# A change to a kernel

A Trainium2 kernel in raw Bass. Each change is traced through the code before it is run; then its result is given, and at the end why.

## The inputs

The reference program's inputs, by name, type and shape:

~~~text
L0_attn_x: float32 [4, 512, 128]
L0_attn_Wq: float32 [128, 128]
L0_attn_bq: float32 [128]
L0_attn_Wk: float32 [128, 128]
L0_attn_bk: float32 [128]
L0_attn_Wv: float32 [128, 128]
L0_attn_bv: float32 [128]
L0_ffn_W_enc: float32 [128, 256]
L0_ffn_b_enc: float32 [256]
L0_ffn_W_s2c: float32 [256, 64]
L0_ffn_b_s2c: float32 [64]
L0_ffn_Wr: float32 [64, 8]
L0_ffn_br: float32 [8]
L0_ffn_W1: float32 [8, 64, 128]
L0_ffn_b1: float32 [8, 128]
L0_ffn_W2: float32 [8, 128, 64]
L0_ffn_b2: float32 [8, 64]
L0_ffn_W_c2s: float32 [64, 256]
L0_ffn_b_c2s: float32 [256]
L0_ffn_W_dec: float32 [256, 128]
L0_ffn_b_dec: float32 [128]
L0_ffn_ln_g: float32 [128]
L0_ffn_ln_b: float32 [128]
~~~

## The kernel

This version passes the check below. Parts that the changes do not touch are left out, as marked.

~~~python
from contextlib import ExitStack
import concourse.bass as bass
from concourse import mybir
ALU = mybir.AluOpType
ACT = mybir.ActivationFunctionType
AX_X = mybir.AxisListType.X
F32 = mybir.dt.float32
BF16 = mybir.dt.bfloat16
# ... lines 9 to 15 stand in the diff
    W_enc, b_enc, W_s2c, b_s2c, Wr, br, W1, b1, W2, b2,
    W_c2s, b_c2s, W_dec, b_dec, ln_g, ln_b,
    out,
):
    B, S, D = x.shape
    H = W_enc.shape[1]
    M = W_s2c.shape[1]
    E = Wr.shape[1]
    EH = W1.shape[2]
    T = S // P
    TH = T // 2
    SH = S // 2
    HC = H // P
    assert D == P and EH == P and M == 64 and E == 8 and T * D == 512 and HC == 2
    SCALE = float(D) ** -0.5
# ... lines 31 to 33 left out
    x_dram = x.rearrange("b (p t) d -> b p t d", t=T)
    out_dram = out.rearrange("b (p t) d -> b p t d", t=T)
    gates_dram = [nc.dram_tensor(f"gates{b}", [E, S], F32) for b in range(B)]
    with ExitStack() as ctx:
        def sb(name, shape, dt=F32):
            return ctx.enter_context(nc.sbuf_tensor(name, shape, dt))
        def psum(name, shape):
            return ctx.enter_context(nc.psum_tensor(name, shape, F32))
        def sem(name):
            return ctx.enter_context(nc.semaphore(name))
        ident = sb("ident", [P, P])
        ones = sb("ones", [P, P])
        ones_bf = sb("ones_bf", [P, P], BF16)
        expert_no = sb("expert_no", [P, E])
        minus_half = sb("minus_half", [P, T])
# ... lines 49 to 55 stand in the diff
        wv_stats = sb("wv_stats", [P, 6])
        wv_mean = sb("wv_mean", [P, 2])
# ... lines 58 to 64 left out
        w_s2c = sb("w_s2c", [P, HC, M])
        b_cont = sb("b_cont", [P, 1])
# ... lines 67 to 86 left out
        x_in = sb("x_in", [P, B, T, D])
        x_mid = sb("x_mid", [P, B, T, D])
        x_out = sb("x_out", [P, B, T, D])
        xn = sb("xn", [P, 2, T, D])
        xnT = sb("xnT", [P, 2, S])
        yT = sb("yT", [P, 2, S])
# ... lines 93 to 102 left out
        cont = sb("cont", [P, 2, SH])
# ... lines 104 to 123 left out
        zn = sb("zn", [P, 2, T, D])
        LN_X, LN_ATT, LN_MID, LN_DEC, LN_Z = range(5)
        HALVES = [(0, TH), (TH, T)]
        def parts(n, b):
            if n in (LN_ATT, LN_MID):
                return HALVES
            if n == LN_X:
                return HALVES if b < 2 else [(0, T)]
            return HALVES if b == B - 1 else [(0, T)]
        def parts_done(n, b, i):
            return sum(len(parts(n, k)) for k in range(b)) + i + 1
        stats = sb("stats", [P, 5, 2, T, 6])
        mean_var = sb("mean_var", [P, 5, 2, T, 2])
# ... lines 137 to 142 stand in the diff
        ps_t = psum("ps_t", [P, S])
# ... lines 144 to 149 stand in the diff
            return (ps_c if b == 0 else ps_o)[:, c]
        def logit_banks(b):
            return ps_c if b == 0 else ps_o
        def hidden_banks(b, e):
            banks = ps_s if e // 2 % 2 == 0 else ps_o if b == B - 1 else ps_c
            return banks[:, :, e % 2 * SH:(e % 2 + 1) * SH]
        def gates_bank(b):
            return ps_a if b == B - 1 else ps_c[:, 1]
        def token_halves(ap):
            return ap.rearrange("p (h s) -> p h s", h=2)
        def decoded(b, t):
            if b == B - 1 and t >= TH:
                return ps_a[:, t * P:(t + 1) * P]
            return (ps_t if b == B - 1 else ps_c[:, 0])[:, t * P:(t + 1) * P]
        d_x = [sem(f"d_x{b}") for b in range(B)]
        d_qk = sem("d_qk")
        d_wv = sem("d_wv")
        d_rows = sem("d_rows")
        d_enc = sem("d_enc")
        d_s2c = sem("d_s2c")
# ... lines 170 to 181 left out
        g_ones = sem("g_ones")
        g_s2c = sem("g_s2c")
# ... lines 184 to 189 stand in the diff
        pe_bias = sem("pe_bias")
        pe_bcont = sem("pe_bcont")
        pe_bdec = sem("pe_bdec")
        pe_b2 = sem("pe_b2")
        pe_xnT = sem("pe_xnT")
        pe_y = sem("pe_y")
# ... lines 196 to 209 left out
        a_xnT = sem("a_xnT")
        a_wqk = sem("a_wqk")
        a_wa = sem("a_wa")
        a_y = sem("a_y")
        a_v = sem("a_v")
        a_exp = sem("a_exp")
        a_pT = sem("a_pT")
# ... lines 217 to 219 left out
        a_cont = sem("a_cont")
        a_e2 = sem("a_e2")
        a_gT = sem("a_gT")
# ... lines 223 to 228 stand in the diff
        v_bias = sem("v_bias")
        v_bias2 = sem("v_bias2")
# ... lines 231 to 237 left out
        v_xn = sem("v_xn")
# ... lines 239 to 245 left out
        v_diff = sem("v_diff")
        v_gate = sem("v_gate")
# ... lines 248 to 261 stand in the diff
            for half in range(2):
                sp.dma_start(bias_rows[R_S2C:R_S2C + 1, half * M:(half + 1) * M], row(b_s2c)).then_inc(d_rows, 16)
            sp.dma_start(x_in[:, 1], x_dram[1]).then_inc(d_x[1], 16)
            sp.dma_start(w_s2c_raw[:, :, :], W_s2c.rearrange("(c p) m -> p c m", p=P)).then_inc(d_s2c, 16)
            sp.dma_start(w_enc[:, :], W_enc).then_inc(d_enc, 16)
            for half in range(2):
                sp.dma_start(w_r[half * M:(half + 1) * M], Wr).then_inc(d_router, 16)
            sp.dma_start(br_all[:, :], br.partition_broadcast(P)).then_inc(d_router, 16)
            sp.dma_start(w2[:, :, :], W2.rearrange("e h m -> h e m")).then_inc(d_w2, 16)
            sp.dma_start(b2_rows[:, :], b2).then_inc(d_w2, 16)
            sp.dma_start(w_dec_raw[:, :, :], W_dec.rearrange("(c p) d -> p c d", p=P)).then_inc(d_dec, 16)
            sp.dma_start(b_dec_row[:, :], row(b_dec)).then_inc(d_dec, 16)
            for half in range(2):
                sp.dma_start(w1[half * M:(half + 1) * M], W1.rearrange("e m h -> m e h")).then_inc(d_w1, 16)
            sp.dma_start(x_in[:, 2], x_dram[2]).then_inc(d_x[2], 16)
            for half in range(2):
                sp.dma_start(w_c2s[half * M:(half + 1) * M], W_c2s).then_inc(d_c2s, 16)
            sp.dma_start(g_all[:, :], ln_g.partition_broadcast(P)).then_inc(d_ln, 16)
            sp.dma_start(b_all[:, :], ln_b.partition_broadcast(P)).then_inc(d_ln, 16)
# ... lines 281 to 287 stand in the diff
                sp.dma_start(gates_dram[b].ap(), gateT[0:E, b % 2]).then_inc(d_gate_out, 16)
                sp.wait_ge(d_gate_out, 16 * (b + 1))
                if b >= 2:
                    sp.wait_ge(v_gated, E * (b - 1))
                for j in range(4):
                    two = slice(2 * j, 2 * j + 2)
                    sp.dma_start(gate_all[:, b % 2, two],
# ... lines 295 to 303 left out
        def _(pool):
# ... lines 305 to 311 left out
            nc.gpsimd.affine_select(out=centre[:, :], in_=centre[:, :], compare_op=ALU.not_equal, fill=1.0 - 1.0 / P,
                                    base=0, pattern=[[-1, P]], channel_multiplier=1).then_inc(g_centre, 1)
            nc.gpsimd.memset(inv_row[:, :], 1.0 / P).then_inc(g_centre, 1)
            nc.gpsimd.memset(ones[:, :], 1.0).then_inc(g_ones, 1)
            def inverse_std(n, b, i):
                t0, t1 = parts(n, b)[i]
# ... lines 318 to 323 stand in the diff
            nc.gpsimd.memset(ones_bf[:, :], 1.0).then_inc(g_ones, 1)
            for h in range(2):
                inverse_std(LN_X, 1, h)
            pool.wait_ge(d_s2c, 16)
            nc.gpsimd.tensor_scalar(w_s2c[:, :, :], w_s2c_raw[:, :, :], 0.5, None, ALU.mult).then_inc(g_s2c, 1)
# ... lines 329 to 331 left out
            for e in range(E):
                nc.gpsimd.memset(expert_no[:, e:e + 1], float(e)).then_inc(g_const, 1)
            nc.gpsimd.memset(gateT[:, :, :], 0.0).then_inc(g_zero_rows, 1)
            for h in range(2):
                inverse_std(LN_ATT, 0, h)
                inverse_std(LN_MID, 0, h)
            inverse_std(LN_X, 2, 0)
            for h in range(2):
# ... lines 340 to 377 stand in the diff
                                     ACT.Identity).then_inc(a_v, 1)
            def exps(b, t):
                act.wait_ge(v_max, T * b + t + 1)
                nc.scalar.activation(probs[:, b % 2, t], ps_s[:, t % 2], ACT.Exp, bias=neg_max[:, b % 2, t:t + 1],
                                     accum_out=prob_sum[:, b % 2, t:t + 1]).then_inc(a_exp, 1)
            def pT_out(b, t):
                act.wait_ge(pe_pT, T * b + t + 1)
                nc.scalar.activation(probsT[:, b % 2, t], ps_t[:, :].rearrange("p (k q) -> p k q", k=T),
                                     ACT.Identity).then_inc(a_pT, 1)
# ... lines 387 to 391 left out
            def hT_out(b):
                act.wait_ge(pe_hT, b + 1)
                nc.scalar.activation(hT[:, b % 2], ps_a[:, :], ACT.Identity).then_inc(a_hT, 1)
            def spike(b, c):
                act.wait_ge(pe_enc, HC * b + c + 1)
                nc.scalar.activation(spikes[:, b % 2, c], enc_bank(b, c), ACT.Tanh,
                                     bias=bias_half[:, c:c + 1], scale=0.5).then_inc(a_enc, 1)
            def cont_out(b):
# ... lines 400 to 406 stand in the diff
            def gate_out(b):
                act.wait_ge(pe_gT, b + 1)
                if b == 0:
                    act.wait_ge(g_zero_rows, 4)
                if b >= 2:
                    act.wait_ge(d_gate_out, 16 * (b - 1))
                nc.scalar.activation(gateT[0:E, b % 2], gates_bank(b)[0:E], ACT.Identity).then_inc(a_gT, 1)
            def moe_out(b):
                act.wait_ge(pe_moe, b + 1)
                nc.scalar.activation(moeT[:, b % 2], ps_t[:, 0:SH], ACT.Identity).then_inc(a_moe, 1)
            def spike2(b, c):
                act.wait_ge(pe_c2s, b + 1)
                nc.scalar.activation(spikes2[:, b % 2, c].rearrange("p (h s) -> p h s", h=2),
                                     ps_c[:, :, c * SH:(c + 1) * SH], ACT.Tanh,
                                     bias=bias_half[:, HC + c:HC + c + 1], scale=0.5).then_inc(a_c2s, 1)
            def spike2_last(h, c):
                b = B - 1
                act.wait_ge(pe_c2s, b + 1)
                nc.scalar.activation(spikes2[:, b % 2, c, h * SH:(h + 1) * SH], ps_c[:, h, c * SH:(c + 1) * SH],
                                     ACT.Tanh, bias=bias_half[:, HC + c:HC + c + 1], scale=0.5).then_inc(a_c2s, 1)
            def dec_square(b, i):
                if b == B - 1:
                    act.wait_ge(pe_dec, parts_done(LN_DEC, b, i))
                else:
                    act.wait_ge(v_z1, parts_done(LN_DEC, b, i))
# ... lines 432 to 441 stand in the diff
            xnT_out(0)
            y_out(0)
# ... lines 444 to 476 left out
            for b in range(2):
# ... lines 478 to 485 left out
                if b >= 1:
# ... lines 487 to 498 stand in the diff
                if more:
# ... lines 500 to 502 left out
                    values_out(m + 1)
# ... lines 504 to 522 stand in the diff
            dec_square(2, 0)
            moe_out(3)
            for h in range(2):
                for c in range(HC):
# ... lines 527 to 579 stand in the diff
                    pe.wait_ge(a_exp, T * b + t - 1)
                nc.tensor.matmul(ps_s[:, t % 2], yT[:, b % 2, t * P:(t + 1) * P], xnT[:, b % 2],
                                 start=True, stop=True).then_inc(pe_s, 1)
            def turn_probs(b, t):
# ... lines 584 to 589 stand in the diff
                    mm = nc.tensor.transpose(ps_t[:, k * P:(k + 1) * P], probs[:, b % 2, t, k * P:(k + 1) * P],
                                             ident[:, :])
                mm.then_inc(pe_pT, 1)
            def attend(b, t):
                pe.wait_ge(a_pT, T * b + t + 1)
                if t == 0:
                    pe.wait_ge(a_v, b + 1)
                if b >= 1 and t % TH == 0:
                    pe.wait_ge(v_mid, T * (b - 1) + t + TH)
                if b == B - 1 and t == 0:
                    pe.wait_ge(v_logit, B - 2)
                for k in range(T):
                    mm = nc.tensor.matmul(attn_out(t), probsT[:, b % 2, t, k], v[:, b % 2, k],
# ... lines 603 to 605 left out
            def turn_h(b):
# ... lines 607 to 611 left out
                for t in range(T):
                    mm = nc.tensor.transpose(ps_a[:, t * P:(t + 1) * P], hn[:, b % 2, t], ident[:, :])
                mm.then_inc(pe_hT, 1)
            def encode(b, c):
                pe.wait_ge(a_hT, b + 1)
                if c == 0:
# ... lines 618 to 621 left out
                    elif b < B - 1:
# ... lines 623 to 625 left out
                nc.tensor.matmul(enc_bank(b, c), w_enc[:, c * P:(c + 1) * P], hT[:, b % 2],
# ... lines 627 to 637 stand in the diff
            def route(b):
                pe.wait_ge(a_cont, b + 1)
                if b == 0:
                    pe.wait_ge(d_router, 48)
                for u in range(TH):
                    for h in range(2):
                        half = slice(h * M, (h + 1) * M)
                        mm = nc.tensor.matmul(logit_banks(b)[:, h, u * E:(u + 1) * E],
                                              cont[half, b % 2, u * P:(u + 1) * P], w_r[half, :], start=True, stop=True)
                mm.then_inc(pe_logit, 1)
            def turn_gates(b):
                pe.wait_ge(v_gate, 9 * (b + 1))
                for t in range(T):
                    mm = nc.tensor.transpose(gates_bank(b)[0:E, t * P:(t + 1) * P], gate[:, b % 2, t], ident[:, :])
                mm.then_inc(pe_gT, 1)
            def hidden_pair(b, p):
                if p == 0:
                    if b == 0:
                        pe.wait_ge(d_w1, 32)
                    elif b >= 2:
                        pe.wait_ge(v_gated, E * (b - 1) + 6)
                if p == 1:
                    if b == B - 1:
                        pe.wait_ge(v_logit, B)
                    else:
                        pe.wait_ge(a_gT, b + 1)
                        if b >= 1:
                            pe.wait_ge(v_z1, b)
                            pe.wait_ge(a_dec_square, T * b)
                if p >= 2:
                    pe.wait_ge(v_gated, E * b + 2 * (p - 1))
                for e in range(2 * p, 2 * p + 2):
                    for h in range(2):
                        half = slice(h * M, (h + 1) * M)
                        mm = nc.tensor.matmul(hidden_banks(b, e)[:, h], w1[half, e], cont[half, b % 2],
                                              start=True, stop=True)
                mm.then_inc(pe_h, 1)
# ... lines 675 to 686 left out
            def expert_out(b, e):
                pe.wait_ge(v_gated, E * b + e + 1)
                for h in range(2):
                    mm = nc.tensor.matmul(ps_t[h * M:(h + 1) * M, 0:SH], w2[:, e], gated[:, e, h * SH:(h + 1) * SH],
# ... lines 691 to 693 left out
            def to_spikes(b):
# ... lines 695 to 700 left out
                for c in range(HC):
                    for h in range(2):
                        half = slice(h * M, (h + 1) * M)
                        mm = nc.tensor.matmul(ps_c[:, h, c * SH:(c + 1) * SH], w_c2s[half, c * P:(c + 1) * P],
                                              moeT[half, b % 2], start=True, stop=True)
                mm.then_inc(pe_c2s, 1)
            def decode(b, t):
                if b == 0 and t == 0:
                    pe.wait_ge(v_bdec, 7)
                if b < B - 1 and t == 0:
                    pe.wait_ge(a_c2s, HC * (b + 1))
                nc.tensor.matmul(decoded(b, t), ones_bf[:, :], b_dec_stack[:, :], start=True, stop=False)
                for c in range(HC):
                    mm = nc.tensor.matmul(decoded(b, t), spikes2[:, b % 2, c, t * P:(t + 1) * P], w_dec[:, c],
                                          start=False, stop=(c == HC - 1))
# ... lines 716 to 723 stand in the diff
            scores(0, 0)
            scores(0, 1)
            project_v(0)
            pe.wait_ge(d_rows, 16 * 5)
            nc.tensor.transpose(ps_c[:, 0, 0:ROWS], bias_rows[:, :], ident[0:ROWS, 0:ROWS]).then_inc(pe_bias, 1)
# ... lines 729 to 738 left out
            for h in range(2):
                for c in range(HC):
                    mm = nc.tensor.matmul(ps_c[h * M:(h + 1) * M, 1, 0:1], w_s2c[:, c], ones[:, 0:1],
# ... lines 742 to 764 left out
            for e in range(E):
                mm = nc.tensor.matmul(ps_c[0:E, 1, 0:M], b1_diag[:, e], w2[:, e], start=(e == 0), stop=(e == E - 1))
            mm.then_inc(pe_b2, 1)
# ... lines 768 to 773 left out
            turn_x(2)
# ... lines 775 to 783 stand in the diff
                turn_probs(m, 0)
                scores(m, 2)
                if b >= 1:
                    decode(b - 1, 0)
# ... lines 788 to 793 stand in the diff
                    decode(b - 1, 3)
                attend(m, 1)
# ... lines 796 to 802 stand in the diff
                    project_y(m + 1)
                attend(m, 3)
                hidden_pair(b, 0)
                hidden_pair(b, 1)
                if more:
                    project_v(m + 1)
# ... lines 809 to 825 left out
                to_cont(n)
# ... lines 827 to 838 stand in the diff
            expert_biases(2)
# ... lines 840 to 849 stand in the diff
            expert_out(2, 6)
            expert_out(2, 7)
# ... lines 852 to 865 stand in the diff
            for h in range(2):
                pe.wait_ge(a_c2s, HC * (B - 1) + HC * (h + 1))
                for t in range(*HALVES[h]):
                    decode(B - 1, t)
        @block.vector
        def _(dve):
            def statistics(n, b, i, source):
                t0, t1 = parts(n, b)[i]
# ... lines 874 to 876 left out
                for t in range(t0, t1):
                    dve.wait_ge(v_stats[n], T * b + t + 1)
                    nc.vector.bn_aggr(mean_var[:, n, b % 2, t], stats[:, n, b % 2, t]).then_inc(v_mv[n], 1)
                dve.wait_ge(v_mv[n], T * b + t1)
                nc.vector.tensor_scalar(var_eps[:, n, b % 2, part], mean_var[:, n, b % 2, part, 1], EPS, None,
                                        ALU.add).then_inc(v_veps[n], 1)
            def normed(n, b, i, source, result, done):
                t0, t1 = parts(n, b)[i]
                dve.wait_ge(g_rstd[n], parts_done(n, b, i))
                for t in range(t0, t1):
                    nc.vector.tensor_scalar(result(t), source(t), mean_var[:, n, b % 2, t, 0:1], inv(n, b, t),
                                            ALU.subtract, ALU.mult).then_inc(done, 1)
# ... lines 889 to 896 stand in the diff
                    normed(LN_X, b, i, lambda t: x_in[:, b, t], lambda t: xn[:, b % 2, t], v_xn)
            def row_max(b, t):
                dve.wait_ge(pe_s, T * b + t + 1)
                nc.vector.tensor_reduce(neg_max[:, b % 2, t:t + 1], ps_s[:, t % 2], AX_X, ALU.max,
                                        negate=True).then_inc(v_max, 1)
            def attn_var(b, h):
                dve.wait_ge(a_exp, T * b + TH * (h + 1))
# ... lines 904 to 920 left out
            def router_top(b):
                i = b % 2
                dve.wait_ge(pe_logit, b + 1)
                if b == 0:
                    dve.wait_ge(d_router, 48)
                nc.vector.tensor_tensor(logits[:, i].rearrange("p (r u) e -> p r u e", r=2),
                                        logit_banks(b)[:, :, 0:2 * E].rearrange("p r (u e) -> p r u e", u=2),
                                        br_all[:, :].unsqueeze(1).unsqueeze(1).to_broadcast([P, 2, 2, E]),
                                        ALU.add).then_inc(v_logit, 1)
                dve.wait_ge(v_logit, b + 1)
                for t in range(T):
                    nc.vector.max(top[:, i, t], logits[:, i, t]).then_inc(v_top, 1)
                dve.wait_ge(v_top, T * (b + 1))
                nc.vector.tensor_tensor(top_diff[:, i], top[:, i, :, 1], top[:, i, :, 0],
                                        ALU.subtract).then_inc(v_diff, 1)
                for t in range(T):
                    nc.vector.max_index(top_no[:, i, t], top[:, i, t], logits[:, i, t]).then_inc(v_topno, 1)
# ... lines 938 to 960 left out
            def gate_hidden(b, e):
                dve.wait_ge(pe_h, E // 2 * b + e // 2 + 1)
                dve.wait_ge(d_gate_in[b % 2][e // 2], 16 * (b // 2 + 1))
                if e == 0 and b >= 1:
                    dve.wait_ge(pe_moe, b)
                nc.vector.scalar_tensor_tensor(token_halves(gated[:, e]), hidden_banks(b, e), b1_minus[:, e:e + 1],
                                               token_halves(gate_all[:, b % 2, e]),
                                               ALU.max, ALU.mult).then_inc(v_gated, 1)
            def dec_scale(b, i):
                t0, t1 = parts(LN_DEC, b)[i]
                if b == B - 1:
                    dve.wait_ge(a_dec_square, T * b + t1)
                else:
                    dve.wait_ge(pe_dec, parts_done(LN_DEC, b, i))
                if b == 0:
                    dve.wait_ge(d_ln, 32)
                bank = (ps_a if b == B - 1 and i else ps_t)[:, :] if b == B - 1 else ps_c[:, 0]
                nc.vector.tensor_tensor(z1[:, b % 2, t0:t1], bank[:, t0 * P:t1 * P].rearrange("p (t d) -> p t d", d=D),
                                        g_all[:, :].unsqueeze(1).to_broadcast([P, t1 - t0, D]),
                                        ALU.mult).then_inc(v_z1, 1)
            def dec_var(b, i):
                t0, t1 = parts(LN_DEC, b)[i]
                dve.wait_ge(a_dec_square, T * b + t1)
                nc.vector.tensor_scalar(var_eps[:, LN_DEC, b % 2, t0:t1], dec_square_sum[:, b % 2, t0:t1], 1.0 / D, EPS,
                                        ALU.mult, ALU.add).then_inc(v_veps[LN_DEC], 1)
            def z_stats(b, i):
                dve.wait_ge(g_rstd[LN_DEC], parts_done(LN_DEC, b, i))
                dve.wait_ge(v_z1, parts_done(LN_DEC, b, i))
                t0, t1 = parts(LN_Z, b)[i]
                for t in range(t0, t1):
                    nc.vector.scalar_tensor_tensor(z[:, b % 2, t], z1[:, b % 2, t], inv(LN_DEC, b, t), b_all[:, :],
# ... lines 992 to 1013 stand in the diff
            x_norm(1)
            dve.wait_ge(pe_bias, 1)
            nc.vector.tensor_copy(bias_cols[:, :], ps_c[:, 0, 0:ROWS]).then_inc(v_bias, 1)
            dve.wait_ge(v_bias, 1)
            nc.vector.tensor_scalar(bias_half[:, 0:HC], bias_cols[:, R_ENC:R_ENC + HC], 0.5, None,
                                    ALU.mult).then_inc(v_bias2, 1)
            nc.vector.tensor_scalar(bias_half[:, HC:2 * HC], bias_cols[:, R_C2S:R_C2S + HC], 0.5, None,
                                    ALU.mult).then_inc(v_bias2, 1)
# ... lines 1022 to 1045 left out
            nc.vector.tensor_scalar(b1_minus[:, :], bias_cols[:, R_B1:R_B1 + E], -1.0, None, ALU.mult).then_inc(v_b1, 1)
# ... lines 1047 to 1049 left out
            row_max(1, 2)
            mid_norm(0, 0)
            mid_stats(0, 1)
            row_max(1, 3)
# ... lines 1054 to 1065 stand in the diff
            dve.wait_ge(v_bdec, 2)
            nc.vector.tensor_tensor(b_dec_rest[:, :], b_dec_sum[:, :], b_dec_hi[:, :], ALU.subtract).then_inc(v_bdec, 1)
# ... lines 1068 to 1072 left out
            nc.vector.tensor_tensor(b_dec_stack[64:65], b_dec_rest[64:65], b_dec_mid[64:65], ALU.subtract).then_inc(
                v_bdec, 1)
            attn_var(1, 1)
# ... lines 1076 to 1086 stand in the diff
                if b >= 1:
                    router_top(b)
                row_max(m, 2)
                if b >= 1:
                    router_gates(b)
                row_max(m, 3)
                if b >= 1:
                    dec_scale(b - 1, 0)
                attn_var(m, 0)
                if b >= 1:
                    dec_var(b - 1, 0)
                mid_stats(m, 0)
# ... lines 1099 to 1104 stand in the diff
                mid_stats(m, 1)
                gate_hidden(b, 2)
                gate_hidden(b, 3)
# ... lines 1108 to 1156 stand in the diff
        "L0_ffn_ln_g", "L0_ffn_ln_b"]
def kernel(**inputs):
# ... lines 1159 to 1173 left out
~~~

## The check

Each version is built for the chip and then run in the instruction-level simulator with its race detector on. The run must end, and the outputs must be finite and agree with the reference within bounds. A version can fail by a data race, a semaphore race, a deadlock, NaN or inf, wrong values, a read of memory that it has not written, or a refusal by the build. The simulator fills memory that was never written with NaN and refuses most reads of bytes that still belong to an earlier tile.

## Change 1, to the kernel above

~~~diff
--- before.py
+++ after.py
@@ -9,7 +9,7 @@
 U32 = mybir.dt.uint32
 P = 128
 EPS = 1e-5
-WARM_UP = 13
+WARM_UP = 9
 def attention_moe_block(
     nc: bass.Bass,
     x, Wq, bq, Wk, bk, Wv, bv,
@@ -49,7 +49,8 @@
         centre = sb("centre", [P, P])
         inv_row = sb("inv_row", [1, P])
         w_qkv = sb("w_qkv", [P, 3, D])
-        b_qkv = sb("b_qkv", [1, 3, D])
+        b_qk = sb("b_qk", [P, 2])
+        bv_row = sb("bv_row", [1, D])
         w_qkT = sb("w_qkT", [P, 2, D])
         w_a = sb("w_a", [P, D])
         wv = sb("wv", [P, D])
@@ -137,6 +138,8 @@
         eps_term = sb("eps_term", [P, 2, T])
         var_eps = sb("var_eps", [P, 5, 2, T])
         rstd = sb("rstd", [P, 5, 2, T])
+        minus_mean = sb("minus_mean", [P, 2, T])
+        mean_rstd = sb("mean_rstd", [P, 2, T])
         warm = sb("warm", [P, 1])
         zeros = sb("zeros", [P, 4 * P], BF16)
         ps_s = psum("ps_s", [P, 2, S])
@@ -144,6 +147,12 @@
         ps_a = psum("ps_a", [P, S])
         ps_o = psum("ps_o", [P, 2, S])
         ps_c = psum("ps_c", [P, 2, S])
+        def xnT_halves(b):
+            return [(ps_a, 0, S)] if b else [(ps_a, 0, SH), (ps_t, SH, S)]
+        def y_halves(b):
+            return [(ps_a, 0, S)] if b else [(ps_o[:, 0], 0, SH), (ps_o[:, 1], SH, S)]
+        def cont_bank(b):
+            return ps_a if b else ps_t
         def attn_out(t):
             return ps_o[:, t // TH, t % TH * P:(t % TH + 1) * P]
         def enc_bank(b, c):
@@ -184,6 +193,8 @@
         g_zero_rows = sem("g_zero_rows")
         g_warm = sem("g_warm")
         g_rstd = [sem(f"g_rstd{n}") for n in range(5)]
+        g_mean = sem("g_mean")
+        g_out = sem("g_out")
         pe_wqk = sem("pe_wqk")
         pe_wa = sem("pe_wa")
         pe_wv = sem("pe_wv")
@@ -223,6 +234,7 @@
         a_moe = sem("a_moe")
         a_c2s = sem("a_c2s")
         a_dec_square = sem("a_dec_square")
+        a_zn = sem("a_zn")
         v_zeros = sem("v_zeros")
         v_wv = sem("v_wv")
         v_wdec = sem("v_wdec")
@@ -248,14 +260,16 @@
         v_gated = sem("v_gated")
         v_z1 = sem("v_z1")
         v_z = sem("v_z")
-        v_zn = sem("v_zn")
+        v_mean = sem("v_mean")
+        v_zc = sem("v_zc")
         v_out = sem("v_out")
         block = ctx.enter_context(nc.Block())
         @block.sync
         def _(sp):
             def row(vec, n=1):
                 return vec.rearrange("(a d) -> a d", a=n)
-            sp.dma_start(x_in[:, 0], x_dram[0]).then_inc(d_x[0], 16)
+            for t0, t1 in HALVES:
+                sp.dma_start(x_in[:, 0, t0:t1], x_dram[0, :, t0:t1]).then_inc(d_x[0], 16)
             sp.dma_start(bias_rows[R_ENC:R_ENC + HC, :], row(b_enc, HC)).then_inc(d_rows, 16)
             sp.dma_start(bias_rows[R_C2S:R_C2S + HC, :], row(b_c2s, HC)).then_inc(d_rows, 16)
             sp.dma_start(bias_rows[R_B1:R_B1 + E, :], b1).then_inc(d_rows, 16)
@@ -281,7 +295,10 @@
             sp.dma_start(x_in[:, 3], x_dram[3]).then_inc(d_x[3], 16)
             def store(b, i):
                 t0, t1 = parts(LN_Z, b)[i]
-                sp.wait_ge(v_out, parts_done(LN_Z, b, i))
+                if b < B - 1:
+                    sp.wait_ge(g_out, b + 1)
+                else:
+                    sp.wait_ge(v_out, t1)
                 sp.dma_start(out_dram[b, :, t0:t1], x_out[:, b, t0:t1]).then_inc(d_out, 16)
             for b in range(B):
                 sp.wait_ge(a_gT, b + 1)
@@ -318,6 +335,14 @@
                 part = (slice(None), n, b % 2, slice(t0, t1))
                 pool.wait_ge(v_veps[n], parts_done(n, b, i))
                 nc.gpsimd.tensor_tensor(rstd[part], var_eps[part], minus_half[:, t0:t1], ALU.pow).then_inc(g_rstd[n], 1)
+            def minus_means(b):
+                pool.wait_ge(g_rstd[LN_Z], b + 1)
+                pool.wait_ge(v_mean, b + 1)
+                nc.gpsimd.tensor_tensor(mean_rstd[:, b % 2], minus_mean[:, b % 2], rstd[:, LN_Z, b % 2],
+                                        ALU.mult).then_inc(g_mean, 1)
+            def z_add(b):
+                pool.wait_ge(a_zn, T * (b + 1))
+                nc.gpsimd.tensor_tensor(x_out[:, b], zn[:, b % 2], x_mid[:, b], ALU.add).then_inc(g_out, 1)
             pool.wait_ge(g_const, 1)
             for h in range(2):
                 inverse_std(LN_X, 0, h)
@@ -340,38 +365,51 @@
                 inverse_std(LN_ATT, 1, h)
                 inverse_std(LN_MID, 1, h)
             inverse_std(LN_X, 3, 0)
-            for b in range(B):
+            for b in range(2):
                 m = b + 2
-                if m < B:
-                    inverse_std(LN_ATT, m, 0)
+                inverse_std(LN_ATT, m, 0)
                 if b >= 1:
                     inverse_std(LN_DEC, b - 1, 0)
-                if m < B:
-                    inverse_std(LN_MID, m, 0)
-                    inverse_std(LN_ATT, m, 1)
+                inverse_std(LN_MID, m, 0)
+                inverse_std(LN_ATT, m, 1)
                 if b >= 1:
                     inverse_std(LN_Z, b - 1, 0)
-                if m < B:
-                    inverse_std(LN_MID, m, 1)
-            for h in range(2):
-                inverse_std(LN_DEC, B - 1, h)
-                inverse_std(LN_Z, B - 1, h)
+                    minus_means(b - 1)
+                inverse_std(LN_MID, m, 1)
+                if b >= 1:
+                    z_add(b - 1)
+            for b in range(1, 3):
+                inverse_std(LN_DEC, b, 0)
+                inverse_std(LN_Z, b, 0)
+                minus_means(b)
+                if b == 1:
+                    z_add(b)
+            inverse_std(LN_DEC, B - 1, 0)
+            inverse_std(LN_DEC, B - 1, 1)
+            inverse_std(LN_Z, B - 1, 0)
+            inverse_std(LN_Z, B - 1, 1)
+            z_add(2)
         @block.scalar
         def _(act):
             def w_out():
                 act.wait_ge(pe_wqk, 1)
-                nc.scalar.activation(w_qkT[:, :, :], ps_c[:, 0, 0:2 * D].rearrange("p (i d) -> p i d", i=2),
-                                     ACT.Identity).then_inc(a_wqk, 1)
+                act.wait_ge(d_qk, 64)
+                for i in range(2):
+                    nc.scalar.activation(w_qkT[:, i], ps_c[:, 0, i * D:(i + 1) * D], ACT.Identity,
+                                         bias=b_qk[:, i:i + 1], scale=float(P)).then_inc(a_wqk, 1)
                 act.wait_ge(pe_wa, 1)
-                nc.scalar.activation(w_a[:, :], ps_c[:, 1, 0:D], ACT.Identity, scale=SCALE).then_inc(a_wa, 1)
+                nc.scalar.activation(w_a[:, :], ps_c[:, 1, 0:D], ACT.Identity, scale=SCALE / P ** 2).then_inc(a_wa, 1)
             def xnT_out(b):
-                act.wait_ge(pe_xnT, b + 1)
-                if b == 0:
-                    act.wait_ge(g_ones, 1)
-                nc.scalar.activation(xnT[:, b % 2], ps_a[:, :], ACT.Identity, bias=ones[:, 0:1]).then_inc(a_xnT, 1)
+                for i, (bank, s0, s1) in enumerate(xnT_halves(b)):
+                    act.wait_ge(pe_xnT, b + i + (b > 0) + 1)
+                    if b == 0:
+                        act.wait_ge(g_ones, 1)
+                    nc.scalar.activation(xnT[:, b % 2, s0:s1], bank[:, s0:s1], ACT.Identity,
+                                         bias=ones[:, 0:1]).then_inc(a_xnT, 1)
             def y_out(b):
-                act.wait_ge(pe_y, b + 1)
-                nc.scalar.activation(yT[:, b % 2], ps_a[:, :], ACT.Identity).then_inc(a_y, 1)
+                for i, (bank, s0, s1) in enumerate(y_halves(b)):
+                    act.wait_ge(pe_y, b + i + (b > 0) + 1)
+                    nc.scalar.activation(yT[:, b % 2, s0:s1], bank[:, s0:s1], ACT.Identity).then_inc(a_y, 1)
             def values_out(b):
                 act.wait_ge(pe_v, b + 1)
                 nc.scalar.activation(v[:, b % 2], (ps_a[:, :] if b else ps_o[:, 1]).rearrange("p (t d) -> p t d", t=T),
@@ -400,7 +438,7 @@
                 act.wait_ge(pe_cont, b + 1)
                 if b == 0:
                     act.wait_ge(v_bcont, 1)
-                nc.scalar.activation(cont[:, b % 2], ps_a[:, 0:SH], ACT.Identity, bias=b_cont[:, :]).then_inc(a_cont, 1)
+                nc.scalar.activation(cont[:, b % 2], cont_bank(b)[:, 0:SH], ACT.Identity, bias=b_cont[:, :]).then_inc(a_cont, 1)
             def second_exp(b):
                 act.wait_ge(v_diff, b + 1)
                 nc.scalar.activation(e2[:, b % 2], top_diff[:, b % 2], ACT.Exp).then_inc(a_e2, 1)
@@ -432,10 +470,18 @@
                 for t in range(*parts(LN_DEC, b)[i]):
                     nc.scalar.activation(dec_squares[:, b % 2, t], decoded(b, t), ACT.Square,
                                          accum_out=dec_square_sum[:, b % 2, t:t + 1]).then_inc(a_dec_square, 1)
-            for i, (weight, bias) in enumerate(((Wq, bq), (Wk, bk), (Wv, bv))):
-                arrived = d_wv if i == 2 else d_qk
-                act.dma_start(w_qkv[:, i], weight).then_inc(arrived, 16)
-                act.dma_start(b_qkv[:, i], bias.rearrange("(a d) -> a d", a=1)).then_inc(arrived, 16)
+            def z_norm(b):
+                act.wait_ge(g_mean, b + 1)
+                act.wait_ge(g_rstd[LN_Z], b + 1)
+                for t in range(T):
+                    nc.scalar.activation(zn[:, b % 2, t], z[:, b % 2, t], ACT.Identity, bias=mean_rstd[:, b % 2, t:t + 1],
+                                         scale=rstd[:, LN_Z, b % 2, t:t + 1]).then_inc(a_zn, 1)
+            for i, weight in enumerate((Wq, Wk)):
+                act.dma_start(w_qkv[:, i], weight).then_inc(d_qk, 16)
+            for i, bias in enumerate((bq, bk)):
+                act.dma_start(b_qk[:, i:i + 1], bias.rearrange("(d a) -> d a", a=1)).then_inc(d_qk, 16)
+            act.dma_start(w_qkv[:, 2], Wv).then_inc(d_wv, 16)
+            act.dma_start(bv_row[:, :], bv.rearrange("(a d) -> a d", a=1)).then_inc(d_wv, 16)
             act.wait_ge(g_warm, 1)
             nc.scalar.activation(warm[:, :], warm[:, :], ACT.Exp).then_inc(a_warm, 1)
             w_out()
@@ -487,12 +533,12 @@
                     second_exp(b)
                 exps(m, 2)
                 pT_out(m, 1)
+                gate_out(b)
                 exps(m, 3)
                 if b >= 1:
                     dec_square(b - 1, 0)
                 pT_out(m, 2)
                 attn_squares(m, 0)
-                gate_out(b)
                 if more:
                     xnT_out(m + 1)
                 pT_out(m, 3)
@@ -504,19 +550,22 @@
                 hT_out(n)
                 spike(n, 0)
                 spike(n, 1)
+                if b >= 1:
+                    z_norm(b - 1)
                 moe_out(b)
                 cont_out(n)
-            hT_out(3)
             for c in range(HC):
                 spike2(1, c)
+            hT_out(3)
             second_exp(2)
+            gate_out(2)
             spike(3, 0)
             spike(3, 1)
-            gate_out(2)
             dec_square(1, 0)
             cont_out(3)
             second_exp(3)
             gate_out(3)
+            z_norm(1)
             moe_out(2)
             for c in range(HC):
                 spike2(2, c)
@@ -527,53 +576,64 @@
                     spike2_last(h, c)
             for h in range(2):
                 dec_square(B - 1, h)
+            z_norm(2)
         @block.tensor
         def _(pe):
             def fold_weights():
                 pe.wait_ge(g_centre, 2)
                 pe.wait_ge(d_qk, 64)
                 for i in range(2):
-                    nc.tensor.matmul(ps_c[:, 0, i * D:(i + 1) * D], w_qkv[:, i], centre[:, :], start=True, stop=False)
-                    mm = nc.tensor.matmul(ps_c[:, 0, i * D:(i + 1) * D], b_qkv[:, i], inv_row[:, :],
-                                          start=False, stop=True)
+                    mm = nc.tensor.matmul(ps_c[:, 0, i * D:(i + 1) * D], w_qkv[:, i], centre[:, :],
+                                          start=True, stop=True)
                 mm.then_inc(pe_wqk, 1)
                 pe.wait_ge(d_wv, 32)
-                nc.tensor.matmul(ps_o[:, 0, 0:D], centre[:, :], w_qkv[:, 2], start=True, stop=False)
-                nc.tensor.matmul(ps_o[:, 0, 0:D], inv_row[:, :], b_qkv[:, 2], start=False, stop=True).then_inc(pe_wv, 1)
-                pe.wait_ge(a_wqk, 1)
+                nc.tensor.matmul(ps_s[:, 1, 0:D], centre[:, :], w_qkv[:, 2], start=True, stop=False)
+                nc.tensor.matmul(ps_s[:, 1, 0:D], inv_row[:, :], bv_row[:, :], start=False, stop=True).then_inc(pe_wv, 1)
+                pe.wait_ge(a_wqk, 2)
                 nc.tensor.matmul(ps_c[:, 1, 0:D], w_qkT[:, 0], w_qkT[:, 1], start=True, stop=True).then_inc(pe_wa, 1)
+            def warm_up(count):
+                for _ in range(count):
+                    nc.tensor.matmul(ps_t[:, :], zeros[:, 0:P], zeros[:, :], start=True, stop=True)
             def turn_x(b):
-                pe.wait_ge(v_xn, T * (b + 1))
                 if b == 0:
                     pe.wait_ge(g_const, 2)
                 elif b == 1:
-                    pe.wait_ge(a_y, 1)
+                    pe.wait_ge(a_y, 2)
                 elif b == 2:
                     pe.wait_ge(a_hT, 1)
                 else:
                     pe.wait_ge(a_v, 3)
-                for t in range(T):
-                    mm = nc.tensor.transpose(ps_a[:, t * P:(t + 1) * P], xn[:, b % 2, t], ident[:, :])
-                mm.then_inc(pe_xnT, 1)
+                for bank, s0, s1 in xnT_halves(b):
+                    for t in range(s0 // P, s1 // P):
+                        pe.wait_ge(v_xn, T * b + t + 1)
+                        mm = nc.tensor.transpose(bank[:, t * P:(t + 1) * P], xn[:, b % 2, t], ident[:, :])
+                    mm.then_inc(pe_xnT, 1)
             def project_y(b):
-                pe.wait_ge(a_xnT, b + 1)
                 if b == 0:
                     pe.wait_ge(a_wa, 1)
-                if b == 2:
-                    pe.wait_ge(a_cont, 1)
-                nc.tensor.matmul(ps_a[:, :], w_a[:, :], xnT[:, b % 2], start=True, stop=True).then_inc(pe_y, 1)
+                for i, (bank, s0, s1) in enumerate(y_halves(b)):
+                    pe.wait_ge(a_xnT, b + i + (b > 0) + 1)
+                    nc.tensor.matmul(bank[:, s0:s1], w_a[:, :], xnT[:, b % 2, s0:s1],
+                                     start=True, stop=True).then_inc(pe_y, 1)
             def project_v(b):
                 if b == 0:
                     pe.wait_ge(v_wv, 3)
+                    pe.wait_ge(a_y, 2)
                 else:
-                    pe.wait_ge(a_y, b + 1)
+                    pe.wait_ge(a_y, b + 2)
                 for t in range(T):
                     mm = nc.tensor.matmul((ps_a if b else ps_o[:, 1])[:, t * P:(t + 1) * P],
                                           xnT[:, b % 2, t * P:(t + 1) * P], wv[:, :], start=True, stop=True)
                 mm.then_inc(pe_v, 1)
             def scores(b, t):
-                if t == 0:
-                    pe.wait_ge(a_y, b + 1)
+                if b == 0 and t == 0:
+                    pe.wait_ge(a_xnT, 2)
+                if b == 0:
+                    pe.wait_ge(a_y, t // TH + 1)
+                elif t == 0:
+                    pe.wait_ge(a_y, b + 2)
+                if b == 0 and t == 1:
+                    pe.wait_ge(v_wv, 3)
                 if b == B - 1 and t < 2:
                     pe.wait_ge(v_gated, 6)
                 elif T * b + t >= 2:
@@ -584,6 +644,8 @@
                 pe.wait_ge(a_exp, T * b + t + 1)
                 if T * b + t >= 1:
                     pe.wait_ge(a_pT, T * b + t)
+                if t == 0 and b == 2:
+                    pe.wait_ge(a_cont, 1)
                 if t == 0 and b == B - 1:
                     pe.wait_ge(a_moe, 1)
                 for k in range(T):
@@ -627,11 +689,11 @@
                                  start=True, stop=True).then_inc(pe_enc, 1)
             def to_cont(b):
                 if b == 0:
-                    pe.wait_ge(a_xnT, 3)
+                    pe.wait_ge(a_pT, 2 * T)
                 for c in range(HC):
                     pe.wait_ge(a_enc, HC * b + c + 1)
                     for h in range(2):
-                        mm = nc.tensor.matmul(ps_a[h * M:(h + 1) * M, 0:SH], w_s2c[:, c],
+                        mm = nc.tensor.matmul(cont_bank(b)[h * M:(h + 1) * M, 0:SH], w_s2c[:, c],
                                               spikes[:, b % 2, c, h * SH:(h + 1) * SH],
                                               start=(c == 0), stop=(c == HC - 1))
                 mm.then_inc(pe_cont, 1)
@@ -716,8 +778,7 @@
                 if any(t == t1 - 1 for _, t1 in parts(LN_DEC, b)):
                     mm.then_inc(pe_dec, 1)
             pe.wait_ge(v_zeros, 1)
-            for _ in range(WARM_UP):
-                nc.tensor.matmul(ps_t[:, :], zeros[:, 0:P], zeros[:, :], start=True, stop=True)
+            warm_up(WARM_UP)
             fold_weights()
             turn_x(0)
             project_y(0)
@@ -775,9 +836,9 @@
             to_cont(0)
             project_y(2)
             route(0)
-            project_v(2)
             scores(2, 0)
             scores(2, 1)
+            project_v(2)
             for b in range(2):
                 n, m = b + 1, b + 2
                 more = m + 1 < B
@@ -788,6 +849,7 @@
                     decode(b - 1, 1)
                 attend(m, 0)
                 turn_probs(m, 1)
+                turn_gates(b)
                 scores(m, 3)
                 if b >= 1:
                     decode(b - 1, 2)
@@ -796,7 +858,6 @@
                 turn_probs(m, 2)
                 if more:
                     turn_x(m + 1)
-                turn_gates(b)
                 attend(m, 2)
                 turn_probs(m, 3)
                 if more:
@@ -827,12 +888,12 @@
                 to_spikes(b)
                 route(n)
             turn_h(3)
+            hidden_pair(2, 0)
             for t in range(T):
                 decode(1, t)
+            turn_gates(2)
             encode(3, 0)
             encode(3, 1)
-            turn_gates(2)
-            hidden_pair(2, 0)
             to_cont(3)
             hidden_pair(2, 1)
             route(3)
@@ -840,10 +901,10 @@
             expert_out(2, 0)
             expert_out(2, 1)
             hidden_pair(2, 2)
+            turn_gates(3)
             expert_out(2, 2)
             expert_out(2, 3)
             hidden_pair(2, 3)
-            turn_gates(3)
             expert_out(2, 4)
             expert_out(2, 5)
             hidden_pair(3, 0)
@@ -852,14 +913,16 @@
             hidden_pair(3, 1)
             to_spikes(2)
             expert_biases(3)
-            for t in range(T):
-                decode(2, t)
             expert_out(3, 0)
             expert_out(3, 1)
             hidden_pair(3, 2)
+            decode(2, 0)
+            decode(2, 1)
             expert_out(3, 2)
             expert_out(3, 3)
             hidden_pair(3, 3)
+            decode(2, 2)
+            decode(2, 3)
             for e in range(4, E):
                 expert_out(3, e)
             to_spikes(3)
@@ -889,8 +952,8 @@
             def inv(n, b, t):
                 return rstd[:, n, b % 2, t:t + 1]
             def x_stats(b):
-                dve.wait_ge(d_x[b], 16)
                 for i in range(len(parts(LN_X, b))):
+                    dve.wait_ge(d_x[b], 16 if b else 16 * (i + 1))
                     statistics(LN_X, b, i, lambda t: x_in[:, b, t])
             def x_norm(b):
                 for i in range(len(parts(LN_X, b))):
@@ -992,22 +1055,28 @@
                                                    ALU.mult, ALU.add).then_inc(v_z, 1)
                 dve.wait_ge(v_z, T * b + t1)
                 statistics(LN_Z, b, i, lambda t: z[:, b % 2, t])
-            def z_norm(b, i):
-                normed(LN_Z, b, i, lambda t: z[:, b % 2, t], lambda t: zn[:, b % 2, t], v_zn)
-            def z_add(b, i):
-                t0, t1 = parts(LN_Z, b)[i]
-                dve.wait_ge(v_zn, T * b + t1)
-                nc.vector.tensor_tensor(x_out[:, b, t0:t1], zn[:, b % 2, t0:t1], x_mid[:, b, t0:t1],
-                                        ALU.add).then_inc(v_out, 1)
+            def z_means(b):
+                nc.vector.tensor_scalar(minus_mean[:, b % 2], mean_var[:, LN_Z, b % 2, :, 0], -1.0, None,
+                                        ALU.mult).then_inc(v_mean, 1)
+            def z_centre(i):
+                for t in range(*parts(LN_Z, B - 1)[i]):
+                    nc.vector.tensor_scalar(zn[:, (B - 1) % 2, t], z[:, (B - 1) % 2, t],
+                                            mean_var[:, LN_Z, (B - 1) % 2, t, 0:1], None, ALU.subtract).then_inc(v_zc, 1)
+            def z_add(i):
+                dve.wait_ge(g_rstd[LN_Z], parts_done(LN_Z, B - 1, i))
+                for t in range(*parts(LN_Z, B - 1)[i]):
+                    dve.wait_ge(v_zc, t + 1)
+                    nc.vector.scalar_tensor_tensor(x_out[:, B - 1, t], zn[:, (B - 1) % 2, t], inv(LN_Z, B - 1, t),
+                                                   x_mid[:, B - 1, t], ALU.mult, ALU.add).then_inc(v_out, 1)
             nc.vector.memset(zeros[:, :], 0.0).then_inc(v_zeros, 1)
             x_stats(0)
             x_norm(0)
             dve.wait_ge(pe_wv, 1)
-            nc.vector.bn_stats(wv_stats[:, :], ps_o[:, 0, 0:D]).then_inc(v_wv, 1)
+            nc.vector.bn_stats(wv_stats[:, :], ps_s[:, 1, 0:D]).then_inc(v_wv, 1)
             dve.wait_ge(v_wv, 1)
             nc.vector.bn_aggr(wv_mean[:, :], wv_stats[:, :]).then_inc(v_wv, 1)
             dve.wait_ge(v_wv, 2)
-            nc.vector.tensor_scalar(wv[:, :], ps_o[:, 0, 0:D], wv_mean[:, 0:1], None, ALU.subtract).then_inc(v_wv, 1)
+            nc.vector.tensor_scalar(wv[:, :], ps_s[:, 1, 0:D], wv_mean[:, 0:1], None, ALU.subtract).then_inc(v_wv, 1)
             x_stats(1)
             row_max(0, 0)
             row_max(0, 1)
@@ -1054,12 +1123,12 @@
             mid_norm(0, 1)
             x_stats(2)
             attn_var(1, 0)
-            x_norm(2)
             dve.wait_ge(pe_bdec, 1)
             nc.vector.tensor_copy(b_dec_sum[:, :], ps_c[:, 0, 0:D]).then_inc(v_bdec, 1)
             dve.wait_ge(pe_b2, 1)
             dve.wait_ge(g_zero_rows, 3)
             nc.vector.tensor_tensor(b2_plus[0:E, :], ps_c[0:E, 1, 0:M], b2_rows[:, :], ALU.add).then_inc(v_b2, 1)
+            x_norm(2)
             mid_stats(1, 0)
             dve.wait_ge(v_bdec, 1)
             nc.vector.tensor_copy(b_dec_hi[:, :], b_dec_sum[:, :]).then_inc(v_bdec, 1)
@@ -1076,11 +1145,11 @@
             mid_norm(1, 0)
             mid_stats(1, 1)
             mid_norm(1, 1)
+            x_stats(3)
             router_top(0)
+            row_max(2, 0)
             router_gates(0)
-            row_max(2, 0)
             row_max(2, 1)
-            x_stats(3)
             x_norm(3)
             for b in range(2):
                 m = b + 2
@@ -1099,6 +1168,7 @@
                 attn_var(m, 1)
                 if b >= 1:
                     z_stats(b - 1, 0)
+                    z_means(b - 1)
                 mid_norm(m, 0)
                 gate_hidden(b, 0)
                 gate_hidden(b, 1)
@@ -1108,49 +1178,41 @@
                 mid_norm(m, 1)
                 for e in range(4, E):
                     gate_hidden(b, e)
-                if b >= 1:
-                    z_norm(b - 1, 0)
                 if m + 1 < B:
                     row_max(m + 1, 0)
                     row_max(m + 1, 1)
-                if b >= 1:
-                    z_add(b - 1, 0)
             router_top(2)
             router_gates(2)
             dec_scale(1, 0)
             dec_var(1, 0)
             z_stats(1, 0)
+            z_means(1)
+            router_top(3)
             gate_hidden(2, 0)
             gate_hidden(2, 1)
-            router_top(3)
-            gate_hidden(2, 2)
-            gate_hidden(2, 3)
             router_gates(3)
-            for e in range(4, E):
+            for e in range(2, E):
                 gate_hidden(2, e)
-            z_norm(1, 0)
-            z_add(1, 0)
+            for e in range(4):
+                gate_hidden(3, e)
+            for e in range(4, 6):
+                gate_hidden(3, e)
             dec_scale(2, 0)
-            gate_hidden(3, 0)
-            gate_hidden(3, 1)
+            for e in range(6, E):
+                gate_hidden(3, e)
             dec_var(2, 0)
-            gate_hidden(3, 2)
-            gate_hidden(3, 3)
-            for e in range(4, E):
-                gate_hidden(3, e)
             z_stats(2, 0)
+            z_means(2)
             dec_var(B - 1, 0)
             dec_scale(B - 1, 0)
-            z_norm(2, 0)
-            z_add(2, 0)
             dec_var(B - 1, 1)
+            dec_scale(B - 1, 1)
             z_stats(B - 1, 0)
-            dec_scale(B - 1, 1)
-            z_norm(B - 1, 0)
+            z_centre(0)
             z_stats(B - 1, 1)
-            z_add(B - 1, 0)
-            z_norm(B - 1, 1)
-            z_add(B - 1, 1)
+            z_add(0)
+            z_centre(1)
+            z_add(1)
 _INS = ["L0_attn_x", "L0_attn_Wq", "L0_attn_bq", "L0_attn_Wk", "L0_attn_bk", "L0_attn_Wv", "L0_attn_bv",
         "L0_ffn_W_enc", "L0_ffn_b_enc", "L0_ffn_W_s2c", "L0_ffn_b_s2c", "L0_ffn_Wr", "L0_ffn_br", "L0_ffn_W1",
         "L0_ffn_b1", "L0_ffn_W2", "L0_ffn_b2", "L0_ffn_W_c2s", "L0_ffn_b_c2s", "L0_ffn_W_dec", "L0_ffn_b_dec",
~~~

### Trace

1. Hunks in order.
- WARM_UP goes 13 to 9. `b_qkv` becomes `b_qk` [P,2] and `bv_row` [1,D]. New: `minus_mean`, `mean_rstd`.
- Helpers: `xnT_halves` (ps_a/ps_t for b=0), `y_halves` (two ps_o banks for b=0), `cont_bank` (ps_t for b=0). Semaphores `g_mean, g_out, a_zn, v_mean, v_zc` are new.
- SP: x[0] loads as two DMAs on `d_x[0]`; `store` waits `g_out` or `v_out`.
- Pool: `minus_means`, `z_add`, reordered tail.
- ACT: `w_out` with bias and scale, split xnT/y, `z_norm`, weight DMAs, earlier `gate_out`.
- PE: fold, turn_x, project, scores and to_cont waits; tail order.
- DVE: `x_stats` waits, `z_means/z_centre/z_add`, wv statistics in ps_s[:,1], reordering.

2. Weight fold. Formerly the PSUM held W-centred + b/P. ACT now gives P*(W-centred)+b, which is P times that; the product carries P², and `scale=SCALE / P ** 2` removes it. Is `b_qk` loaded before use? d_qk gets two weights and two biases, 64, and `act.wait_ge(d_qk, 64)` is the full total. d_wv is 32, also full. `a_wqk` reaches 2 and PE waits 2. Values are unchanged.

3. ps_s[:,1] now holds Wv. DVE reads it until v_wv=3; `scores(0, 1)` is its next writer and has `pe.wait_ge(v_wv, 3)`. `scores(0,0)` writes bank 0. Ordered.

4. First batch transposes. T=4, SH=256. turn_x(0) writes t=0,1 to ps_a and t=2,3 to ps_t, with pe_xnT 1 and 2. ACT waits 1 and 2, giving a_xnT 1 and 2. project_y(0) writes ps_o banks 0 and 1 after a_xnT 1, 2. scores(0,0) takes all of xnT after a_xnT 2, and yT half 0 after a_y 1; t=2,3 wait a_y 2. project_v(0) overwrites ps_o[:,1] after a_y 2. For b=1 the waits are b+2=3, matching 2+1; for b=3, 5. turn_x(1) reuses ps_a after a_y 2. The counts agree.

5. cont(0) in ps_t. to_cont(0) waits a_pT 8, the last read of batch 1's ps_t. The next ps_t writer, turn_probs(2,0), waits `a_cont, 1`. project_y(2) no longer needs a_cont because ps_a was not used; it waits a_xnT 4. Ordered.

6. The x[0] load. SP issues
`for t0, t1 in HALVES:` `sp.dma_start(x_in[:, 0, t0:t1], x_dram[0, :, t0:t1]).then_inc(d_x[0], 16)`
with no wait between. Two DMAs, both 128 partitions, are in flight on one semaphore whose final value is 32.
DVE does `dve.wait_ge(d_x[b], 16 if b else 16 * (i + 1))`: for b=0, i=0 it waits 16, and for i=1 it waits 32.
Can 16 be reached without the first DMA being complete? The Trainium skill (DMA: Bandwidth & Descriptors) says each of up to 16 engines adds its own +1 when its own share lands, that completion is not FIFO per issuing engine, and that a count wait shared by two in-flight DMAs may pass before the earlier one has landed. Ten increments of the first plus six of the second make 16. `statistics(LN_X, 0, 0, ...)` then reads x_in[:,0,0:2] with some partitions not landed. Nothing else orders DVE after the first DMA: the statistics are its first consumer, after only the zeros memset. The wait of 16 can be met by different increments.

7. Does the earlier code have a partial wait of this kind? d_rows waits 80 (five DMAs, all), d_router 48 (all), d_w1 32 (all), d_ln 32 (all), and d_gate_out is waited before the next issue. `d_gate_in[b % 2][e // 2]` is indexed per slot and per pair. Each d_x[b] previously had one DMA and a wait of 16. Among the printed waits this one is new in kind; several other DMA waits are left out.

8. z path for b<3. z_means reads mean_var after `dve.wait_ge(v_mv[n], ...)` inside statistics. Pool's minus_means waits g_rstd[LN_Z] b+1 and v_mean b+1. ACT z_norm waits g_mean b+1. Pool z_add waits a_zn 4(b+1). The sum is rstd*z - mean*rstd + x_mid, as before.
Slot reuse: z_stats(2) rewrites z slot 0 after g_rstd[LN_DEC] 3; Pool issues that after z_add(1) and z_add(0), hence after a_zn 8. z_stats(3) rewrites slot 1 after LN_DEC 4, behind the same waits. minus_means(2) rewrites mean_rstd slot 0 behind z_add(0)'s a_zn 4. z_centre writes zn slot 1 after z_add(1): g_rstd[LN_DEC] 4 comes from a later Pool instruction, and each Pool core finishes its own share in turn. Partitions match, so no cross-core read arises.

9. Stores: g_out reaches b+1 for b=0..2. For b=3 v_out rises per t, and store waits t1 = 2 and 4. z_add(0) waits v_zc 1, 2; z_add(1) 3, 4. Consistent.

10. Gates moved earlier. b=1, m=3: DVE runs router_top(1), row_max(3,2), router_gates(1). PE issues scores(3,2) before turn_gates(1), and ACT issues second_exp(1) before gate_out(1). No cycle. gates_bank is ps_c[:,1] while decode(0) uses ps_c[:,0]; decode(0,0) waited a_c2s, so spike2's reads are over.

11. Tail. PE: hidden_pair(2,0) waits v_gated 14, already reached; decode(1) waits a_c2s 4, which ACT now gives before hT_out(3). turn_gates(2) waits v_gate 27, needing second_exp(2), which follows hT_out(3). hidden_pair(2,1) waits a_gT 3, v_z1 2, a_dec_square 8; ACT supplies the last with dec_square(1,0). router_top(3) precedes gate_hidden(2,0) on DVE, and route(3) precedes every PE wait on those v_gated values. turn_gates(3) waits v_gate 36; router_gates(3) follows gate_hidden(2,1), and hidden_pair(2,2) needs only v_gated 18. No loop.
decode(2,0..1) writes ps_c[:,0], while hidden_banks(3,·) uses ps_s and ps_o. DVE dec_scale(2) follows gate_hidden(3,5); decode(2,3) follows hidden_pair(3,3), which waits v_gated 28. This closes.

12. Moved DVE work. x_norm(2) now follows the pe_b2 wait; the expert-bias matmuls stand on PE before turn_x(2), so no cycle. row_max(2,0) before router_gates(0) needs scores(2,0), which follows route(0) and waits on no gates. ACT's order in the left-out lines is not visible; no printed line makes a loop.

13. Weighing. The reorderings and bank changes close. The one fault is step 6: the wait for 16 on `d_x[0]` is met by a mixture of two unordered DMAs' increments. It stands at the first real DVE work and rests on the code, not on timing. The reservation is whether the detector orders two DMAs from one queue. The forecast is a semaphore race on `d_x[0]`, met before anything else.

Verdict before the run: it fails with a semaphore race (chance of passing: 27 in 100).

### Result

The version failed with a semaphore race.

~~~text
SemaphoreRace: DVE (I-1211) waits for semaphore $100 d_x0 >= 16, which can be met by SP (I-52) (incremented it to 16) and also by SP (I-53) (incremented it to 32): on hardware the wait may pass after either.
~~~

## Trying a fix

Step 6 found this fault. SP's I-52 and I-53 are the two half loads of x_in[:, 0], taking `d_x0` to 16 and 32. DVE's I-1211 is `x_stats(0)`'s first wait for 16, which increments of either load can help to meet. Each half needs its own count.

~~~diff
--- before.py
+++ after.py
@@ -172,4 +172,5 @@
             return (ps_t if b == B - 1 else ps_c[:, 0])[:, t * P:(t + 1) * P]
         d_x = [sem(f"d_x{b}") for b in range(B)]
+        d_x_half = sem("d_x_half")
         d_qk = sem("d_qk")
         d_wv = sem("d_wv")
@@ -269,6 +270,6 @@
             def row(vec, n=1):
                 return vec.rearrange("(a d) -> a d", a=n)
-            for t0, t1 in HALVES:
-                sp.dma_start(x_in[:, 0, t0:t1], x_dram[0, :, t0:t1]).then_inc(d_x[0], 16)
+            for (t0, t1), arrived in zip(HALVES, (d_x[0], d_x_half)):
+                sp.dma_start(x_in[:, 0, t0:t1], x_dram[0, :, t0:t1]).then_inc(arrived, 16)
             sp.dma_start(bias_rows[R_ENC:R_ENC + HC, :], row(b_enc, HC)).then_inc(d_rows, 16)
             sp.dma_start(bias_rows[R_C2S:R_C2S + HC, :], row(b_c2s, HC)).then_inc(d_rows, 16)
@@ -954,5 +955,5 @@
             def x_stats(b):
                 for i in range(len(parts(LN_X, b))):
-                    dve.wait_ge(d_x[b], 16 if b else 16 * (i + 1))
+                    dve.wait_ge(d_x_half if b == 0 and i == 1 else d_x[b], 16)
                     statistics(LN_X, b, i, lambda t: x_in[:, b, t])
             def x_norm(b):
~~~

Each half of x_in[:, 0] now has one DMA, one semaphore and a full wait of 16, so no other load can supply its count, and both loads still fly together. One more semaphore is used. The remaining risks are a left-out wait for 32 on `d_x[0]` and a fault in the new Pool and ACT z path or the reordered tail that this first message hid. The printed waits there close, so a pass is more likely than not. Chance of passing: 72 in 100.

The patched version passed the check.

The run confirms that one semaphore per half load closes the race, and no second fault shows; the patched version was not run on a chip. The patch cures the fault and gives up nothing: the two loads still overlap and the statistics of the first half still wait for that half alone. The rest of the change passed only as a whole, so no single hunk of it is proven alone.

## Why change 1 failed

The deciding rule comes from the Trainium skill on DMA: each DMA adds 16 to its semaphore in single increments from engines that finish independently, so when two in flight share one semaphore, a count of 16 does not say that the first has landed. The total of both, 32 here, or a full 16 on a semaphore of its own says that. Before the change one DMA fed `d_x[0]`, so 16 was the full count.

A chip would be exposed too: the skill reports partitions of a freshly landed chunk still reading stale on trn2 under such sharing. This kernel on a chip: not run.

The trace in hindsight. Step 6 decided it, and it holds: the race was at the wait that it named.

The failing run settles the reservation in step 13: the checker does not take the two DMAs from one queue as ordered. The patched version leaves the fold, bank, z-path and tail changes of steps 2 to 5 and 8 to 12 as they were, and it passed.

Step 7 set aside left-out DMA waits, and step 12 left ACT's order open because those lines are not printed. The pass shows no fault in either.

To carry over. When one load is split into several DMAs so that a consumer can start on the first part, check each wait that counts only some of the parts. If a later part's increments are ordered neither after that wait nor after the increments that it counts, a mixture can meet it, and the parts need separate semaphores. A shared semaphore is sound where the wait is for the total, as with `d_rows`, or where the later DMA is issued only after the earlier count has been waited for, as with `d_gate_out`.
